# A change to a kernel

A Trainium2 kernel in raw Bass for eight cores. Each change is traced through the code before it is run; then its result is given, and at the end why.

## The inputs

From the reference program:

~~~python
kernel_name = 'mk_vit_tower_cls_d2_tok_img512_r4_559c61'
~~~

The reference program's inputs, by name, type and shape, before any split over the cores:

~~~text
x: float32 [8, 32, 32, 29]
cls_tok: float32 [1, 1, 128]
L0_tok_W: float32 [29, 128]
L0_attn_Wq: float32 [128, 512]
L0_attn_Wk: float32 [128, 512]
L0_attn_Wv: float32 [128, 1024]
L0_attn_Wo: float32 [1024, 128]
L0_attn_bo: float32 [128]
L0_attn_gamma: float32 [128]
L0_attn_beta: float32 [128]
L0_ffn_W_q: float32 [128, 1024]
L0_ffn_keys: float32 [8, 64, 2, 64]
L0_ffn_down_embed: float32 [16384, 128]
L0_ffn_up_embed: float32 [16384, 128]
L1_attn_kernel: float32 [3, 128, 128]
L1_ffn_r_w1: float32 [128, 32]
L1_ffn_r_b1: float32 [32]
L1_ffn_r_w2: float32 [32, 3]
L1_ffn_r_b2: float32 [3]
L1_ffn_wq0: float32 [128, 128]
L1_ffn_wk0: float32 [128, 128]
L1_ffn_wv0: float32 [128, 128]
L1_ffn_wo0: float32 [128, 128]
L1_ffn_wq1: float32 [128, 128]
L1_ffn_wk1: float32 [128, 64]
L1_ffn_wv1: float32 [128, 64]
L1_ffn_wo1: float32 [128, 128]
L1_ffn_wq2: float32 [128, 128]
L1_ffn_wk2: float32 [128, 16]
L1_ffn_wv2: float32 [128, 16]
L1_ffn_wo2: float32 [128, 128]
~~~

## The kernel

This version passes the check below. Parts that the changes do not touch are left out, as marked.

~~~python
import math
from contextlib import ExitStack
import numpy as np
import concourse.bass as bass
from concourse import mybir
FP32 = mybir.dt.float32
I32 = mybir.dt.int32
FR = mybir.dt.float32r
ALU = mybir.AluOpType
ACT = mybir.ActivationFunctionType
AX = mybir.AxisListType.X
CORES = 8
IMAGES = 2
SEQ = 1025
F = 29
D = 128
H0, K0 = 8, 64
NE_HEADS, NKEYS, DKEY, TOPK = 8, 64, 64, 16
H1, K1 = 8, 16
KV_OPTS = (8, 4, 1)
RH = D // 4
T = 114
NT = 9
SP = T * NT
CH = 342
NC = SP // CH
LAST = SEQ - (NT - 1) * T
BANK = 512
RUN = [TOPK // (i + 1) for i in range(TOPK)]
START = [sum(RUN[:i]) for i in range(TOPK)]
NCAND = sum(RUN)
SINGLES = next(i for i in range(TOPK) if RUN[i] == 1)
REMOVED = -3.0e38
UNITS = H0 * NT
CHUNKS = H0 * NC
STREAM = IMAGES * UNITS
ALL_CHUNKS = IMAGES * CHUNKS
RANK0 = 2048
LN_EPS = 1e-5
POST_EPS = 1e-6
MASKED = -1.0e9
PHASE = 3 * H0
PAIRS = STREAM // 6
STATS_SLOT = 1
RSTD_SLOT = STATS_SLOT + NT
NORM_SLOT = 22
TOKENS_SLOT = 33
SETUP_SLOTS = (25, 26, 28, 29, 31, 32)
OWN_KEYS = ((0, 1, 2, 3), (4, 5, 7, 8), (10, 11, 13, 14))
PEER_KEYS = 56
PEER_VALUES = 59
HIDDEN_STEP = 3
TOKENS_STEP = 1
LAST_SLOTS = 12
GELU_SLOT = 101
OWN_WEIGHTS = 126
OWN_WEIGHTS_T = (127, 128, 129)
OWN_EXPERTS = (130, 132, 133)
OWN_ADDS = (131, 133, 134)
OWN_RSTD = 135
OWN_NORM = (140, 141, 142)
OWN_TOKENS = (141, 142, 143)
STAGED = 3
GROUPS = IMAGES * NC
GROUPS_IN = 4
LOOKS_IN = 3 * GROUPS_IN
TILES = IMAGES * NT
POST_STEPS = 31
def block_of(cc):
    return cc // CHUNKS, cc % CHUNKS // H0, cc % H0
def post_slot(g):
    return PHASE * (g + 1) + 7
def look_slot(g):
    return post_slot(g) + 12
def tile_slot(lt):
    return look_slot(lt // 3) + 8 * (lt % 3)
def post_steps(slot, place):
    found = []
    for g in range(GROUPS - 1):
        k = 3 * (slot - post_slot(g)) + place
        found += [(g, k)] if 0 <= k < POST_STEPS else []
    return found
LOOK_AT = (2, 3, 4, 5, 6, 7, 9, 10, 11, 12, 14, 18)
POOL_AT = (7, 8, 13, 15)
SCALED = 12
def look_steps(slot):
    return [(lt, step) for lt in range(LOOKS_IN) for step in range(len(LOOK_AT)) if tile_slot(lt) + LOOK_AT[step] == slot]
def pool_steps(slot):
    return [(lt, step) for step in (3, 2, 0, 1) for lt in range(LOOKS_IN) if tile_slot(lt) + POOL_AT[step] == slot]
def look_exps(slot):
    return [lt for lt in range(LOOKS_IN) if slot == tile_slot(lt) + 9]
def lookahead_jobs():
    jobs = [(-1, 0, "k", 0, c) for c in range(NC)] + [(-1, 0, "q", 0, 0)] + [(-1, 0, "m", 0, c) for c in range(4)]
    for s in range(STREAM + LAST_SLOTS):
        if s % 3 == 0 and 0 <= s // 3 - 3 < ALL_CHUNKS:
            jobs.append((s, 0, "o", 0, s // 3 - 3))
        for p, slots in enumerate(OWN_KEYS):
            if s in slots[:NC]:
                jobs.append((s, 0, "k", p + 1, slots.index(s)))
            if s == slots[NC]:
                jobs.append((s, 0, "q", p + 1, 0))
        if s % 6 == 1 and 4 <= s // 6 + 1 < PAIRS:
            jobs.append((s, 0, "q", s // 6 + 1, 0))
        if s % 6 in (2, 4, 5) and 0 <= (s - PEER_KEYS) // 6 < 4:
            jobs.append((s, 0, "k", 4 + (s - PEER_KEYS) // 6, (2, 4, 5).index(s % 6)))
        if s < PHASE:
            jobs.append((s, 2, "v", s // 3, s % 3))
        if s % 3 != 1 and 0 <= s - PEER_VALUES < 3 * PHASE // 2:
            m = 2 * ((s - PEER_VALUES) // 3) + (s - PEER_VALUES) % 3
            jobs.append((s, 2, "v", H0 + m // 3, m % 3))
        if s in SETUP_SLOTS:
            jobs.append((s, 2, "w", 0, SETUP_SLOTS.index(s)))
        if 0 <= s - TOKENS_SLOT < NC:
            jobs.append((s, 2, "t", 0, s - TOKENS_SLOT))
        for g in range(GROUPS - 1):
            if s == look_slot(g) - 1:
                jobs.append((s, 2, "x", 0, g))
            if s == look_slot(g) + 1 and g < GROUPS_IN:
                jobs.append((s, 2, "d", 0, g))
        for kind, slots in (("e", OWN_WEIGHTS_T), ("u", OWN_EXPERTS), ("y", OWN_TOKENS)):
            if s in slots:
                jobs.append((s, 2, kind, 0, slots.index(s)))
        jobs += [(s, 2, "s", 0, 2 * lt + side) for lt in range(LOOKS_IN + 1) for side in range(2)
                 if s == tile_slot(lt) + 3 * side]
    return jobs
JOBS = lookahead_jobs()
FIRST_JOBS = sum(job[0] < 0 for job in JOBS)
def maxima(stage):
    p, c = stage // NC, stage % NC
    return [("max", g * NT + t, part) for g in (2 * p, 2 * p + 1) for t in range(3 * c, 3 * c + 3) for part in range(NC)]
def shift(stage, n):
    return [("shift", 2 * (stage // NC) + n, stage % NC)] if stage < STAGES2 else []
def slot_items(m):
    stages = [maxima(stage) for stage in range(STAGES2)] + [[], []]
    items = []
    if m < 0:
        for k, item in enumerate(stages[0]):
            items += [item] + ([("v", k // 6, 0)] if k % 6 == 5 else [])
        ahead = stages[1][:AHEAD]
        return items + ahead[:2] + shift(0, 0) + ahead[2:3] + shift(0, 1) + ahead[3:]
    stage, r = m // NT, m % NT
    if m < QUADS:
        own = stages[stage + 1][AHEAD + 2 * r:AHEAD + 2 * r + 2] if r < 7 else stages[stage + 2][2 * r - 14:2 * r - 12]
        items += [("score", 2 * m, 0)] + own[:1] + [("score", 2 * m + 1, 0)]
        items += (shift(stage + 1, 1) if r == 8 else []) + own[1:]
    if 1 <= m <= QUADS:
        items += [("values", m - 1, 0)]
    items += shift(stage + 1, 0) if r == 7 else []
    items += [("sum", n, 0) for n in range(STAGES2) if m == min(NT * (n + 1) + 2, QUADS + 1)]
    items += [("norm", n, 0) for n in range(STAGES2) if m == min(NT * (n + 1) + 3, QUADS + 1)]
    return items + [("out", c, 0) for c in range(NC) if m == min(NT * (NC + c + 1) + 4, QUADS + 1)]
AHEAD = 4
STAGES2 = 2 * NC
PASS1 = 4 * NT * 2
QUADS = 2 * NC * NT
PLAN = [item for m in range(-1, QUADS + 2) for item in slot_items(m)]
PAIRED = [item for item in PLAN if item[0] in ("max", "score")]
RING = [item for item in PLAN if item[0] not in ("max", "score", "values")]
BUILDS = [(kind, g, c) for g in range(4) for kind in "qk" for c in range(NC)]
BUILD_BANKS = 5
def through_ring(*item):
    return 1 + RING.index(item)
def paired_before(k, kind):
    return sum(item[0] == kind for item in PAIRED[:k])
def pair_banks(*item):
    return 2 * (PAIRED.index(item) % 3)
def jobs_at(slot, place):
    return [i for i, job in enumerate(JOBS) if job[:2] == (slot, place)]
def is_pair(job):
    return job[2] in "kq"
def pairs_before(i):
    return sum(is_pair(job) for job in JOBS[:i])
def projections_before(i):
    return sum(job[2] in "kqv" for job in JOBS[:i])
def job_of(kind, n, c):
    return next(i for i in range(len(JOBS)) if JOBS[i][2:] == (kind, n, c))
def moves_of(i):
    return 4 if JOBS[i][2] == "k" else 8
def moved_through(i):
    n = pairs_before(i)
    return 16 * sum(moves_of(k) for k in range(i + 1) if is_pair(JOBS[k]) and (n - pairs_before(k)) % STAGED == 0)
def job_bank(i):
    return i if i < FIRST_JOBS else 7
def vit_kernel(nc, x, cls_tok, W, Wq, Wk, Wv, Wo, bo, gamma, beta, W_q, keys, down, up, qkv,
               r_w1, r_b1, r_w2, r_b2, wq, wk, wv, wo, pe, out):
    ctx = ExitStack()
    with ctx:
        def sb(name, shape, dt=FP32):
            return ctx.enter_context(nc.sbuf_tensor(name, shape, dt))
        def signal(name):
            return ctx.enter_context(nc.semaphore(name))
        ps = ctx.enter_context(nc.psum_tensor("ps", [128, 8 * BANK], FP32))
        def banks(first, n, p, w):
            return ps[0:p, first * BANK:(first + n) * BANK].rearrange("p (n w) -> p n w", n=n)[:, :, 0:w]
        ident = sb("ident", [128, 128])
        sum_row = sb("sum_row", [128, 128])
        marks = sb("marks", [128, 3, 2, K1])
        mark = sb("mark", [128, 3])
        q_sign = sb("q_sign", [128, 1])
        k_sign = sb("k_sign", [128, 1])
        ones1 = sb("ones1", [1, 128])
        rank_i = sb("rank_i", [T, NT], I32)
        rank = sb("rank", [T, NT])
        base_ = sb("base", [128, NT, D])
        base = base_[0:T, :, :]
        w_tok = sb("w_tok", [F, D])
        w_k0 = sb("w_k0", [D, H0 * K0])
        w_q0 = sb("w_q0", [D, H0 * K0])
        w_vo = sb("w_vo", [D, H0, D])
        w_o0 = sb("w_o0", [D, H0, D])
        bo_t = sb("bo_t", [T, D])
        gamma_t = sb("gamma_t", [T, D])
        beta_t = sb("beta_t", [T, D])
        w_sim = sb("w_sim", [D, 2 * NE_HEADS * NKEYS])
        w_down = sb("w_down", [D, NCAND])
        w_up = sb("w_up", [NCAND, D])
        w_a1 = sb("w_a1", [D, 3, D])
        rw1 = sb("rw1", [D, RH])
        rb1 = sb("rb1", [RH, 1])
        rw2 = sb("rw2", [RH, 3])
# ... lines 221 to 232 left out
        wo_sel = sb("wo_sel", [128, 2, D])
# ... lines 234 to 262 left out
        def place(name, word, shape, dt=FP32):
            word = (word + 7) // 8 * 8
            words = (math.prod(shape[1:]) + 7) // 8 * 8
            assert word + words <= arena_words
            return nc.alloc_sbuf_tensor_at(name, shape, dt, offset=arena + 4 * word), word + words
# ... lines 268 to 286 left out
        p2 = big[0:T, o:o + 8 * CH].rearrange("p (r j q) -> p r j q", r=4, j=2)
        o = max(o + 8 * CH, 2 * SP + NT * D + 4 * SP)
        q_even, o = place("q_even", o, [T, 4, SP], FR)
        q_odd = nc.alloc_sbuf_tensor_at("q_odd", [T, 4, SP], FR, offset=nc.lookup_mloc(rings).addr)
# ... lines 291 to 309 left out
        def prob_of(n):
            return prob[:, n % 4, :, :]
# ... lines 312 to 327 left out
        STAGES = ("first", "lookup", "second", "argmin", "last")
# ... lines 329 to 401 left out
        ring_ps = signal("ring_ps")
        ring_read = signal("ring_read")
        max_ps = signal("max_ps")
        max_read = signal("max_read")
# ... lines 406 to 415 left out
        dve_seq = signal("dve_seq")
# ... lines 417 to 421 left out
        NLOAD = [0]
        NLATE = [0]
        LOOKS = 2 * LOOKS_IN
        block = ctx.enter_context(nc.Block())
        @block.sync
        def _(sp):
# ... lines 428 to 430 left out
            def load_image(b):
                xb = xs[b, :, :]
                sp.dma_start(xin[1:T, 0, :], xb[0:T - 1, :]).then_inc(x_loaded, 16)
                sp.dma_start(xin[:, 1:NT - 1, :], xb[T - 1:T * (NT - 1) - 1, :]
                             .rearrange("(t p) f -> p t f", p=T)).then_inc(x_loaded, 16)
                sp.dma_start(xin[0:LAST, NT - 1, :], xb[T * (NT - 1) - 1:SEQ - 1, :]).then_inc(x_loaded, 16)
# ... lines 437 to 440 left out
            def load(dst, src):
                NLOAD[0] += 16
                sp.dma_start(dst, src).then_inc(loaded, 16)
# ... lines 444 to 447 left out
            def load_late(dst, src):
                NLATE[0] += 16
                sp.dma_start(dst, src).then_inc(late_loaded, 16)
# ... lines 451 to 468 left out
            def move(i, dst, src, from_rows):
                n = pairs_before(i) % STAGED
                sp.dma_start(dst.bitcast(FP32), src[from_rows, n, :].bitcast(FP32)).then_inc(moved[n], 16)
            def move_keys(i, pair, c):
                if pair >= 4:
                    sp.wait_ge(score_ps, 2 * PHASE + 6 * (pair - 4) + 6)
                for j, rows in enumerate((low, high)):
                    to = (2 * pair % H0 + j, slice(CH * c, CH * (c + 1)))
                    move(i, k_all[low, to[0], to[1]], pair_high, rows)
                    move(i, k_all[high, to[0], to[1]], pair_rest, rows)
            def move_queries(i, pair):
                if pair >= 2:
                    sp.wait_ge(score_ps, 6 * (pair - 1))
                for j, rows in enumerate((low, high)):
                    for half in (low, high):
                        move(i, q_high[half, 2 * (pair % 2) + j, :], pair_high, rows)
                        move(i, q_rest[half, 2 * (pair % 2) + j, :], pair_rest, rows)
# ... lines 486 to 492 left out
            def load_routes():
                sp.wait_ge(routes_free, 1)
                for i, nkv in enumerate(KV_OPTS):
                    sp.dma_start(w_all[:, i, 0:D], wq[i]).then_inc(routes_loaded, 16)
                    for hh in range(H1):
                        kv = hh * nkv // H1
                        for first, w in ((D, wk), (2 * D, wv)):
                            sp.dma_start(w_all[:, i, first + K1 * hh:first + K1 * (hh + 1)],
                                         w[i][:, kv * K1:(kv + 1) * K1]).then_inc(routes_loaded, 16)
                        sp.dma_start(wo_all[32 * (hh % 4):32 * (hh % 4) + K1, i, hh // 4, :],
                                     wo[i][hh * K1:(hh + 1) * K1, :]).then_inc(routes_loaded, 16)
            def finish():
                for c in range(NC):
                    first, end = 3 * c, min(3 * c + 3, NT - 1)
                    sp.wait_ge(ring_read, through_ring("out", c, 0))
                    sp.dma_start(out[T * first:T * end, :].rearrange("(t p) d -> p t d", p=T),
                                 y[:, first:end, :]).then_inc(stored, 16)
                sp.dma_start(out[T * (NT - 1):SEQ, :], y[0:LAST, NT - 1, :]).then_inc(stored, 16)
# ... lines 511 to 513 left out
        ROUTE_LOADS = 16 * len(KV_OPTS) * (1 + 3 * H1)
        @block.gpsimd
        def _(pool):
# ... lines 517 to 536 left out
            def link(ins):
                done[0] += 1
                ins.then_inc(pool_seq, 1)
                pool.wait_ge(pool_seq, done[0])
# ... lines 541 to 559 left out
            def weigh(n):
                pool.wait_ge(marked, n + 1)
                pool.wait_ge(cexp_done, n + 1)
                marks_, w = left[:, n % 2, :, :], prob_of(n)
                link(nc.gpsimd.tensor_scalar(marks_, marks_, REMOVED, None, ALU.is_equal))
                nc.gpsimd.tensor_tensor(w, w, marks_, ALU.mult).then_inc(weighed, 1)
            def normalise_weights(n):
                pool.wait_ge(wsum_ready, n + 1)
                w = prob_of(n)
                over = look_over[:, n % 2, :].rearrange("p (g a) -> p g a", a=1)
                nc.gpsimd.tensor_tensor(w, w, over.broadcast_to([T, NE_HEADS, NCAND]),
                                        ALU.mult).then_inc(wnorm_ready, 1)
            def add_values(cc):
                image, c, _ = block_of(cc)
                sum_ = (xn if image else y)[:, 3 * c:3 * c + 3, :]
                pool.wait_ge(y_added, SCALED)
                pool.wait_ge(values_copied, cc - SCALED + 1)
                nc.gpsimd.tensor_tensor(sum_, sum_, value_sb, ALU.add).then_inc(values_added, 1)
            def stream():
                for s in range(STREAM + LAST_SLOTS + 8):
                    cc = s // 3 - 3
                    if s % 3 == 0 and SCALED <= cc < ALL_CHUNKS:
                        add_values(cc)
                    for lt, step in pool_steps(s):
                        if step < 2:
                            candidates(lt, (step,))
                        elif step == 2:
                            weigh(lt)
                        else:
                            normalise_weights(lt)
# ... lines 590 to 615 left out
            for k in range(2):
                pool.wait_ge(rs_part, k + 1)
                nc.gpsimd.partition_all_reduce(small[0:T, 4 + k:5 + k], small[0:T, 2 + k:3 + k], T,
                                               bass.bass_isa.ReduceOp.max).then_inc(rs_all, 1)
        @block.scalar
        def _(act):
            def copy(dst, src):
                return nc.scalar.activation(dst, src, ACT.Copy)
            def normed_T(k, dst, first):
                act.wait_ge(xnT_ps[k], 1)
                copy(dst[:].rearrange("p (c w) -> p c w", c=NC), banks(first, 3, D, CH)).then_inc(xnT_ready[k], 1)
            def summed_T(k, n):
                act.wait_ge(xnT_ps[k], 1)
                last_ = CH * (NC - 1)
                nc.scalar.activation(xnT[:, 0:last_].rearrange("p (c w) -> p c w", c=NC - 1), banks(0, NC - 1, D, CH),
                                     ACT.Copy, accum_out=token_sums[:, n, 0:1]).then_inc(xnT_ready[k], 1)
                nc.scalar.activation(xnT[:, last_:SEQ], ps[:, (NC - 1) * BANK:(NC - 1) * BANK + SEQ - last_],
                                     ACT.Copy, accum_out=token_sums[:, n, 1:2])
                copy(xnT[:, SEQ:SP], ps[:, (NC - 1) * BANK + SEQ - last_:(NC - 1) * BANK + CH]).then_inc(xnT_ready[k], 1)
            def patches(n):
                act.wait_ge(xT_ps, n)
                copy(xinT.rearrange("p (c w) -> p c w", c=NC), banks(0, 3, F, CH)).then_inc(xT_ready, 1)
            def sims_out(n):
                act.wait_ge(sim_ps, n + 1)
                if n >= 2:
                    act.wait_ge(top_ready, n - 1)
                copy(sims[:, n % 2, :], ps[0:T, 7 * BANK:8 * BANK]).then_inc(sim_sb, 1)
            def look_exp(n):
                act.wait_ge(logit_ready, n + 1)
                nc.scalar.activation(prob_of(n), prob_of(n), ACT.Exp).then_inc(cexp_done, 1)
            def look_hidden(g):
                act.wait_ge(hexp_ps, g + 1)
                tiles = hexp[:, g // NC, 3 * (g % NC):3 * (g % NC) + 3, :]
                copy(tiles.rearrange("p t c -> p (t c)"),
                     ps[0:T, 7 * BANK:7 * BANK + 3 * NCAND]).then_inc(hidden_sb, 1)
            def look_tokens(g):
                act.wait_ge(tokens_ps, NC + g + 1)
                c = g % NC
                copy(xnT_look[:, CH * c:CH * (c + 1)], ps[:, 7 * BANK:7 * BANK + CH]).then_inc(tokens_sb, 1)
            def gelu(n):
                act.wait_ge(hidden_sb, NC * (n + 1))
                nc.scalar.activation(hexp[:, n, :, :], hexp[:, n, :, :], ACT.Gelu).then_inc(gelu_done, 1)
            def weights_T(n):
                act.wait_ge(wexpT_ps, n)
                copy(wexpT.rearrange("p (c w) -> p c w", c=NC), banks(3, 3, NCAND, CH)).then_inc(wexpT_sb, 1)
            def stream():
                def values_out(cc):
                    at = 3 * cc % UNITS
                    act.wait_ge(over_sums_ready, cc - SCALED + 1)
                    act.wait_ge(oproj_done, cc + 1)
                    if cc > SCALED:
                        act.wait_ge(values_added, cc - SCALED)
                    for j in range(3):
                        last = nc.scalar.activation(value_sb[:, j, :], ps[0:T, 7 * BANK + j * D:7 * BANK + (j + 1) * D],
                                                    ACT.Copy, scale=rrec[:, at + j:at + j + 1])
                    last.then_inc(values_copied, 1)
# ... lines 672 to 764 left out
            def second_projections():
                act.wait_ge(q1_ps, 1)
                nc.scalar.activation(q1T.rearrange("p (c w) -> p c w", c=NC), banks(0, 3, D, CH),
                                     ACT.Copy, scale=0.125).then_inc(q1_act, 1)
                act.wait_ge(q1_ps, 2)
                copy(k1T.rearrange("p (c w) -> p c w", c=NC), banks(3, 3, D, CH)).then_inc(k1_ready, 1)
                act.wait_ge(q1_ps, 3)
                copy(v1.rearrange("p (c j) d -> p c (j d)", c=NC), banks(0, 3, T, 3 * D)).then_inc(q1_act, 1)
# ... lines 773 to 815 left out
            def result_chunk(gc):
                g, c = gc // NC, gc % NC
                act.wait_ge(pv3_quad, (gc + 1) * NT)
                copy(o2T[:, g, CH * c:CH * (c + 1)], ps[:, 6 * BANK:6 * BANK + CH]).then_inc(o3_sb, 1)
            def routed_attention():
                for m in range(QUADS + 1):
                    if m < QUADS:
                        kk = LAST if m % NT == NT - 1 else T
                        for n in (2 * m, 2 * m + 1):
                            act.wait_ge(s3_ps, n + 1)
                            if n >= 4:
                                act.wait_ge(pv3_quad, n // 2 - 1)
                            nc.scalar.activation(p2[0:kk, n % 4, :, :], banks(pair_banks("score", n, 0), 2, kk, CH),
                                                 ACT.Exp).then_inc(p3_ready, 1)
                    if m > 0 and m % NT == 0:
                        result_chunk(m // NT - 1)
            def load(dst, src):
                NLOAD[0] += 16
                act.dma_start(dst, src).then_inc(loaded, 16)
# ... lines 835 to 852 left out
        def _(dve):
# ... lines 854 to 862 left out
            def link(ins):
                done[0] += 1
                ins.then_inc(dve_seq, 1)
                dve.wait_ge(dve_seq, done[0])
            def stats_of(src):
                for t in range(NT):
                    last = nc.vector.bn_stats(stats[:, t, :], src[:, t, :])
                link(last)
            RSTD_STEPS = 12
            def counted(ins):
                done[0] += 1
                ins.then_inc(dve_seq, 1)
                return done[0]
# ... lines 876 to 891 left out
            def rstd(eps):
                for step in range(RSTD_STEPS):
                    link(rstd_step(step, eps))
            def rstd_of(src, eps):
                stats_of(src)
                rstd(eps)
            def normalise(dst, src, first=0, end=NT):
                for t in range(first, end):
                    last = nc.vector.tensor_scalar(dst[:, t, :], src[:, t, :], mv[:, t, 0:1],
                                                   rst[:, 0, t:t + 1], ALU.subtract, ALU.mult)
                return last
            def over_tiles(v):
                return v[:].rearrange("p (a n) -> p a n", a=1).broadcast_to([T, NT, D])
            def wide(v):
                return v[:].rearrange("p (c j) d -> p c (j d)", c=NC)
            def row_max(first, dst):
                return nc.vector.tensor_reduce(dst, ps[0:T, first:first + SEQ], axis=AX, op=ALU.max, negate=True)
            def beside_stream(s):
                if 0 <= s - STATS_SLOT < NT:
# ... lines 911 to 970 left out
                def of(v):
                    return v[:, first:end, :]
                def thrice(v):
                    return v[:].rearrange("p (a n) -> p a n", a=1).broadcast_to([T, 3, D])
# ... lines 975 to 1003 left out
            def stream():
                dve.wait_ge(loaded, NLOAD[0])
                nc.vector.tensor_tensor(y[:], xn[:], over_tiles(bo_t), ALU.add)
                def rest(i):
                    n = pairs_before(i) % STAGED
                    dve.wait_ge(high_done, projections_before(i) + 1)
                    nc.vector.tensor_tensor(pair_rest[:, n, :], ps[:, job_bank(i) * BANK:job_bank(i) * BANK + CH],
                                            pair_high[:, n, :].bitcast(FP32), ALU.subtract).then_inc(rest_done, 1)
# ... lines 1012 to 1014 left out
                for s in range(STREAM + LAST_SLOTS):
# ... lines 1016 to 1043 left out
                    if s < STREAM:
# ... lines 1045 to 1049 left out
                        nc.vector.tensor_tensor_reduce(
                            out=mring[:, s % 3, 0:SEQ], in0=ring[:, s % 2, 0:SEQ], in1=mring[:, s % 3, 0:SEQ],
                            scale=-1.0 / math.sqrt(K0), scalar=3.0e38, op0=ALU.add, op1=ALU.min,
                            accum_out=rowmax[:, s % UNITS:s % UNITS + 1]).then_inc(masked, 1)
                    for g, k in post_steps(s, 2):
                        post_step(g, k)
                    own_step(s, 2)
            def best_of_side(n, half):
                src = sims[:, n % 2, :].rearrange("p (g k) -> p g k", k=NKEYS)
                tt = top[:, n // 2 % 2, n % 2, :, :]
                if half == 0:
                    dve.wait_ge(sim_sb, n + 1)
                    for g in range(NE_HEADS):
                        last = nc.vector.max(tt[:, g, 0:8], src[:, g, :])
                    link(last)
                elif half == 1:
# ... lines 1066 to 1068 left out
                else:
                    for g in range(NE_HEADS):
                        last = nc.vector.max(tt[:, g, 8:16], src[:, g, :])
                    last.then_inc(top_ready, 1)
            def best_of_tile(t):
                after = [0, 0]
                for half in range(3):
                    for side in range(2):
# ... lines 1077 to 1083 left out
                        for g in range(NE_HEADS):
                            if half == 1:
                                last = nc.vector.match_replace(src[:, g, :], tt[:, g, 0:8], src[:, g, :], REMOVED)
                            else:
                                places = slice(4 * half, 4 * half + 8)
                                last = nc.vector.max(tt[:, g, places], src[:, g, :])
                        if half == 2:
                            last.then_inc(top_ready, 1)
# ... lines 1092 to 1095 left out
            def mark_best(n, step):
# ... lines 1097 to 1101 left out
                for g in range(NE_HEADS):
                    if step % 2 == 0:
                        last = nc.vector.max(best[:, n % 2, g, places], src[:, g, :])
                    else:
                        last = nc.vector.match_replace(left[:, n % 2, g, :], best[:, n % 2, g, places],
# ... lines 1107 to 1111 left out
            def weight_sums(n):
                dve.wait_ge(weighed, n + 1)
                link(nc.vector.reduce_sum(look_sum[:, n % 2, :], prob_of(n), axis=AX))
                nc.vector.reciprocal(look_over[:, n % 2, :], look_sum[:, n % 2, :]).then_inc(wsum_ready, 1)
            def over_heads(n):
                dve.wait_ge(wnorm_ready, n + 1)
                nc.vector.reduce_sum(wexp[:, n // NT, n % NT, :], prob_of(n).rearrange("p h c -> p c h"),
                                     axis=AX).then_inc(heads_added, 1)
            def look_step(n, step):
                if step < 6:
                    best_of_side(2 * n + step // 3, step % 3)
                elif step < 10:
                    mark_best(n, step - 6)
                elif step == 10:
                    weight_sums(n)
                else:
                    over_heads(n)
            def expert_weights(n):
                dve.wait_ge(gelu_done, n)
                dve.wait_ge(heads_added, n * NT)
                nc.vector.tensor_tensor(wexp[:, n - 1, :, :], wexp[:, n - 1, :, :], hexp[:, n - 1, :, :],
                                        ALU.mult).then_inc(wexp_ready, 1)
            def attend_max(s):
                dve.wait_ge(s1_ps, s + 1)
                row_max(0, rowmax[:, s:s + 1]).then_inc(s1_max, 1)
            def last_post_steps():
                best_of_tile(LOOKS_IN)
                for k in range(POST_STEPS):
                    post_step(GROUPS - 1, k)
                    if k == 8:
                        attend_max(0)
                    if 14 <= k < 30 and k % 4 == 2:
                        mark_best(LOOKS_IN, k // 4 - 3)
# ... lines 1145 to 1164 left out
            def both_cases():
                dve.wait_ge(p1T_ps, NT)
                dve.wait_ge(o1_read, NT)
                whole = both[:]
                link(nc.vector.tensor_tensor(whole, h[:], y[:], ALU.add))
                rstd_of(whole, LN_EPS)
                nc.vector.tensor_copy(mv_y[:], mv[:])
                link(nc.vector.tensor_copy(rst_y[:], rst[:, 0:1, :]))
            def select_case(keep):
                mean, rs = mv[:, :, 0], rst[:, 0, :]
                drop = small[0:T, 30:30 + NT]
                link(nc.vector.tensor_scalar(drop, keep, -1.0, 1.0, ALU.mult, ALU.add))
                nc.vector.tensor_tensor(mv_h[:, :, 0], mv_h[:, :, 0], drop, ALU.mult)
                nc.vector.tensor_tensor(rst_h[:, 0, :], rst_h[:, 0, :], drop, ALU.mult)
                nc.vector.tensor_tensor(mean, mv_y[:, :, 0], keep, ALU.mult)
                link(nc.vector.tensor_tensor(rs, rst_y[:, 0, :], keep, ALU.mult))
                nc.vector.tensor_tensor(mean, mean, mv_h[:, :, 0], ALU.add)
                link(nc.vector.tensor_tensor(rs, rs, rst_h[:, 0, :], ALU.add))
# ... lines 1183 to 1194 left out
                link(nc.vector.tensor_scalar(rs[0:LAST, NT - 1:NT], ps[0:LAST, 7 * BANK + NT - 1:7 * BANK + NT],
                                             -1.0, None, ALU.mult))
                nc.vector.reduce_max(small[0:T, 2:3], rs, axis=AX).then_inc(rs_part, 1)
                dve.wait_ge(rs_all, 1)
                link(nc.vector.scalar_tensor_tensor(eq, rs, small[0:T, 4:5], rank[:], ALU.is_equal, ALU.mult))
                nc.vector.reduce_max(small[0:T, 3:4], eq, axis=AX).then_inc(rs_part, 1)
                dve.wait_ge(rs_all, 2)
                link(nc.vector.tensor_scalar(keep, rank[:], small[0:T, 5:6], None, ALU.not_equal))
                select_case(keep)
                for t in range(NT):
                    last = nc.vector.scalar_tensor_tensor(h[:, t, :], y[:, t, :], keep[:, t:t + 1], h[:, t, :],
                                                          ALU.mult, ALU.add)
                link(last)
            def routed_setup():
                dve.wait_ge(xnT_ready[4], 2)
                nc.vector.tensor_scalar(small[:, 9:10], token_sums[:, 1, 0:1], token_sums[:, 1, 1:2], 1.0 / SEQ,
                                        ALU.add, ALU.mult).then_inc(mean_ready, 1)
                dve.wait_ge(r1_ps, 1)
                nc.vector.tensor_scalar(small[0:RH, 10:11], ps[0:RH, 6 * BANK:6 * BANK + 1], rb1[:], 0.0,
                                        ALU.add, ALU.max).then_inc(r1_ready, 1)
                dve.wait_ge(r2_ps, 1)
                lg, ex, oh = small[0:1, 13:16], small[0:1, 16:19], small[0:1, 50:53]
                link(nc.vector.tensor_tensor(lg, ps[0:1, 7 * BANK:7 * BANK + 3], rb2[:], ALU.add))
                link(nc.vector.reduce_max(small[0:1, 12:13], lg, axis=AX))
                nc.vector.tensor_scalar(lg, lg, small[0:1, 12:13], None, ALU.subtract).then_inc(route_in, 1)
                dve.wait_ge(route_exp, 1)
                link(nc.vector.reciprocal(small[0:1, 11:12], small[0:1, 19:20]))
                link(nc.vector.tensor_scalar(lg, ex, small[0:1, 11:12], None, ALU.mult))
                link(nc.vector.reduce_max(small[0:1, 12:13], lg, axis=AX))
                link(nc.vector.tensor_scalar(oh, lg, small[0:1, 12:13], None, ALU.is_equal))
                link(nc.vector.tensor_tensor(small[0:1, 54:55], oh[:, 0:1], oh[:, 1:2], ALU.mult))
                link(nc.vector.tensor_tensor(oh[:, 1:2], oh[:, 1:2], small[0:1, 54:55], ALU.subtract))
                link(nc.vector.tensor_tensor(small[0:1, 55:56], oh[:, 0:1], oh[:, 1:2], ALU.add))
                nc.vector.tensor_scalar(oh[:, 2:3], small[0:1, 55:56], -1.0, 1.0, ALU.mult,
                                        ALU.add).then_inc(onehot, 1)
                dve.wait_ge(onehot_ps, 1)
                link(nc.vector.tensor_copy(small[:, 57:60], ps[:, 6 * BANK:6 * BANK + 3]))
                def choose(dst, parts):
                    link(nc.vector.tensor_scalar(dst, parts[0], small[:, 57:58], None, ALU.mult))
                    for i in (1, 2):
                        link(nc.vector.scalar_tensor_tensor(dst, parts[i], small[:, 57 + i:58 + i], dst,
                                                            ALU.mult, ALU.add))
                dve.wait_ge(routes_loaded, ROUTE_LOADS)
                dve.wait_ge(thrice_zero, 1)
                choose(w_sel, [w_all[:, i, :] for i in range(3)])
                for n, scale in enumerate((1.0 / math.sqrt(K1), 1.0)):
                    src = w_sel[:, D * n:D * (n + 1)].rearrange("p (h a c) -> p h a c", h=H1, a=1)
                    last = nc.vector.tensor_scalar(w_thrice[:, n, :, 0:3, :], src.broadcast_to([D, H1, 3, K1]),
                                                   scale, None, ALU.mult)
                last.then_inc(wsel_ready, 1)
                for i, (kind, g, c) in enumerate(BUILDS):
                    dve.wait_ge(build_high, i + 1)
                    part = slice(CH * c, CH * (c + 1))
                    sign = q_sign if kind == "q" else k_sign
                    for dst, rows in zip(q_head, head_rows) if kind == "q" else [(k4, slice(0, T))]:
                        last = nc.vector.scalar_tensor_tensor(
                            dst[rows, g, part], qk_high[rows, "qk".index(kind), part].bitcast(FP32), sign[rows, :],
                            ps[rows, i % BUILD_BANKS * BANK:i % BUILD_BANKS * BANK + CH], ALU.mult, ALU.add)
                    last.then_inc(build_read, 1)
                for item in PLAN:
                    if item[0] == "max":
                        pair_max(*item[1:])
                    elif item in RING:
                        ring_step(*item)
                    if item == ("shift", 3, 0):
                        choose(wo_sel[:].rearrange("p g n -> p (g n)"),
                               [wo_all[:, i, :, :].rearrange("p g n -> p (g n)") for i in range(3)])
            over_sums = stage[0:T, 0:3 * 128]
            third_max = stage[0:T, SP + CH:SP + CH + NC * PASS1].rearrange("p (n c) -> p n c", c=NC)
            def stage_max(stage):
                p, c = stage // NC, stage % NC
                tiles = slice(6 * c, 6 * c + 6)
                def of(v):
                    return v[:].rearrange("p (g n) -> p g n", g=4)[:, 2 * p:2 * p + 2, tiles]
                thirds = third_max.rearrange("p (g n) c -> p g n c", g=4)[:, 2 * p:2 * p + 2, tiles, :]
                link(nc.vector.tensor_reduce(of(rowmax), thirds, axis=AX, op=ALU.min))
                link(nc.vector.tensor_copy(of(max_high), of(rowmax)))
                heads = mpad[:, 2 * p:2 * p + 2, 3 * c:3 * c + 3, :].rearrange("p g t (j m) -> p g (t j) m", j=2)
                nc.vector.tensor_copy(heads[:, :, :, 3 * K1], of(max_high).bitcast(FP32))
                nc.vector.tensor_tensor(heads[:, :, :, 3 * K1 + 1], of(rowmax), of(max_high).bitcast(FP32),
                                        ALU.subtract).then_inc(m_ready, 1)
            def pair_max(u, part):
                k = paired_before(PAIRED.index(("max", u, part)), "max")
                width = min(CH, SEQ - CH * part)
                dve.wait_ge(max_ps, k + 1)
                nc.vector.tensor_reduce(third_max[:, 2 * u:2 * u + 2, part],
                                        banks(pair_banks("max", u, part), 2, T, width), axis=AX, op=ALU.max,
                                        negate=True).then_inc(max_read, 1)
                g, t = u // NT, u % NT
                if (g % 2, t % 3, part) == (1, 2, NC - 1):
                    dve.wait_ge(max_read, k + 1)
                    stage_max(g // 2 * NC + t // 3)
            def ring_step(kind, n, c):
                r = RING.index((kind, n, c))
                dve.wait_ge(ring_ps, r + 1)
                bank = ps[:, 7 * BANK:8 * BANK]
                if kind == "v":
                    dve.wait_ge(pads_zero, 1)
                    nc.vector.tensor_copy(v2[:, 3 * n:3 * n + 3, :, 0:K1],
                                          bank[0:T, 0:3 * D].rearrange("p (t h c) -> p t h c", t=3, h=H1)
                                          ).then_inc(ring_read, 1)
                elif kind == "shift":
                    part = slice(CH * c, CH * (c + 1))
                    for q, rows in zip(q_head, head_rows):
                        last = nc.vector.tensor_tensor(q[rows, n, part], bank[rows, 0:CH],
                                                       q[rows, n, part].bitcast(FP32), ALU.add)
                    last.then_inc(ring_read, 1)
                elif kind == "sum":
                    over = small[0:T, 20:20 + 3 * 4]
                    nc.vector.reciprocal(over, bank[0:T, 0:3 * 4]).then_inc(ring_read, 1)
                    dve.wait_ge(ring_read, r + 1)
                    nc.vector.tensor_copy(over_sums.rearrange("p (n c) -> p n c", c=32),
                                          over.rearrange("p (n a) -> p n a", a=1).broadcast_to([T, 12, 32])
                                          ).then_inc(over_ready, 1)
                elif kind == "norm":
                    part = (slice(None), n // NC, slice(CH * (n % NC), CH * (n % NC + 1)))
                    nc.vector.tensor_tensor(o2T[part], o2T[part], bank[:, 0:CH], ALU.mult).then_inc(ring_read, 1)
                else:
                    tiles = (slice(None), slice(3 * n, 3 * n + 3), slice(None))
                    nc.vector.tensor_tensor(y[tiles].rearrange("p t d -> p (t d)"), bank[0:T, 0:3 * D],
                                            h[tiles].rearrange("p t d -> p (t d)"), ALU.add).then_inc(ring_read, 1)
            def first_tokens(dst, n):
                dve.wait_ge(tok_ready, n)
                nc.vector.tensor_tensor(wide(dst), banks(0, 3, T, 3 * D), wide(base), ALU.add).then_inc(tok_read, 1)
                dve.wait_ge(tok_read, n)
            dve.wait_ge(cls_loaded, 32)
            first_tokens(h, 1)
            rstd_of(h, LN_EPS)
            normalise(xn, h).then_inc(xn_ready[0], 1)
# ... lines 1324 to 1341 left out
        def _(pe_):
            def mm(out_, lhsT, rhs, start=True, stop=True):
                return nc.tensor.matmul(out_, lhsT, rhs, start=start, stop=stop)
# ... lines 1345 to 1368 left out
            def three_chunks(first, lhsT, rhs):
                for c in range(NC):
                    last = mm(ps[0:lhsT.shape[1], (first + c) * BANK:(first + c) * BANK + CH], lhsT,
                              rhs[:, CH * c:CH * (c + 1)])
                return last
            def tokens_T(src, width, first=0):
                for t in range(NT):
                    at = (first + t // 3) * BANK + (t % 3) * T
                    last = nc.tensor.transpose(ps[0:width, at:at + T], src[:, t, :], ident[0:T, 0:T])
                return last
            def by_token(first, xT_, rhs):
                for t in range(NT):
                    at = (first + t // 3) * BANK + (t % 3) * D
                    last = mm(ps[0:T, at:at + D], xT_[:, T * t:T * (t + 1)], rhs)
                return last
            def normed_T(k, first):
                pe_.wait_ge(xn_ready[k], 1)
                tokens_T(xn, D, first).then_inc(xnT_ps[k], 1)
                pe_.wait_ge(xnT_ready[k], 1 if k == 0 else 2)
            def patches(n):
                pe_.wait_ge(x_loaded, 48)
                pe_.sem_clear(x_loaded)
                tokens_T(xin, F).then_inc(xT_ps, 1)
                pe_.wait_ge(xT_ready, n)
                pe_.wait_ge(tok_w_loaded, 16)
                by_token(0, xinT, w_tok[:]).then_inc(tok_ready, 1)
            def similarities(n):
                t, side = n // 2 % NT, n % 2
                mm(ps[0:T, 7 * BANK:8 * BANK], xnT_look[:, T * t:T * (t + 1)],
                   w_sim[:, side * BANK:(side + 1) * BANK]).then_inc(sim_ps, 1)
            def expert_output(n):
                pe_.wait_ge(wexp_ready, n + 1)
                tokens_T(wexp[:, n, :, :], NCAND, 3).then_inc(wexpT_ps, 1)
                pe_.wait_ge(wexpT_sb, n)
                by_token(3, wexpT, w_up[:]).then_inc(eout_ps, 1)
            def fuse_weights(i, c):
                if c == 2:
                    pe_.wait_ge(fuse_sb, 2)
                first = job_bank(i) * BANK
                for n in range(4):
                    hh = 4 * (c % 2) + n
                    dst = ps[:, first + n * D:first + (n + 1) * D]
                    if c < 2:
                        last = nc.tensor.transpose(dst, w_vo[:, hh, :], ident[:])
                    else:
                        last = mm(dst, w_vT[:, hh, :], w_o0[:, hh, :])
                last.then_inc(fuse_ps, 1)
# ... lines 1416 to 1514 left out
                def wait_moved(i):
                    pe_.wait_ge(moved[pairs_before(i) % STAGED], moved_through(i))
# ... lines 1517 to 1567 left out
            def values(m):
# ... lines 1569 to 1571 left out
                if m == 0:
                    pe_.wait_ge(ring_read, through_ring("v", NC - 1, 0))
                if kt == 0 and gc >= 1:
                    pe_.wait_ge(o3_sb, gc)
# ... lines 1576 to 1580 left out
            def look_hidden(g):
                for j in range(3):
                    t = 3 * (g % NC) + j
                    at = 7 * BANK + j * NCAND
                    last = mm(ps[0:T, at:at + NCAND], xnT_look[:, T * t:T * (t + 1)], w_down[:])
                last.then_inc(hexp_ps, 1)
            def look_tokens(g):
                pe_.wait_ge(look_ready, g + 1)
                for j in range(3):
                    last = nc.tensor.transpose(ps[:, 7 * BANK + T * j:7 * BANK + T * (j + 1)],
                                               (y, xn)[g // NC][:, 3 * (g % NC) + j, :], ident[0:T, 0:T])
                last.then_inc(tokens_ps, 1)
            def more_similarities(n):
                pe_.wait_ge(sim_sb, n)
                similarities(n)
            def second_projections():
                pe_.wait_ge(xnT_ready[2], NC)
                three_chunks(0, w_a1[:, 0, :], xnT).then_inc(q1_ps, 1)
                three_chunks(3, w_a1[:, 1, :], xnT).then_inc(q1_ps, 1)
                pe_.wait_ge(q1_act, 1)
                by_token(0, xnT, w_a1[:, 2, :]).then_inc(q1_ps, 1)
                pe_.wait_ge(q1_act, 2)
# ... lines 1603 to 1663 left out
            def routed_setup():
                normed_T(4, 0)
                pe_.wait_ge(mean_ready, 1)
                mm(ps[0:RH, 6 * BANK:6 * BANK + 1], rw1[:], small[:, 9:10]).then_inc(r1_ps, 1)
                pe_.wait_ge(r1_ready, 1)
                mm(ps[0:1, 7 * BANK:7 * BANK + 3], small[0:RH, 10:11], rw2[:]).then_inc(r2_ps, 1)
                pe_.wait_ge(onehot, 1)
                mm(ps[:, 6 * BANK:6 * BANK + 3], ones1[:], small[0:1, 50:53]).then_inc(onehot_ps, 1)
                pe_.wait_ge(wsel_ready, 1)
                for i, (kind, g, c) in enumerate(BUILDS):
                    if i >= BUILD_BANKS:
                        pe_.wait_ge(build_read, i - BUILD_BANKS + 1)
                    w = w_thrice[:, "qk".index(kind), 2 * g:2 * g + 2, :, :].rearrange("p h r c -> p (h r c)")
                    mm(ps[:, i % BUILD_BANKS * BANK:i % BUILD_BANKS * BANK + CH], w,
                       xnT[:, CH * c:CH * (c + 1)]).then_inc(build_ps, 1)
                pe_.wait_ge(build_read, len(BUILDS))
                pe_.wait_ge(pads_zero, 1)
            def pair_free(k):
                if k >= 3 and PAIRED[k - 3][0] == "max":
                    pe_.wait_ge(max_read, paired_before(k - 2, "max"))
                elif k >= 3:
                    pe_.wait_ge(p3_ready, paired_before(k - 2, "score"))
            def pair_max(u, part):
                pair_free(PAIRED.index(("max", u, part)))
                g, t, first = u // NT, u % NT, pair_banks("max", u, part)
                for j in range(2):
                    at = (first + j) * BANK
                    last = mm(ps[0:T, at:at + CH], q_head[j][:, g, T * t:T * (t + 1)], k4[0:T, g, CH * part:CH * (part + 1)])
                last.then_inc(max_ps, 1)
            def pair_scores(n):
                gc, kt = n // 2 // NT, n // 2 % NT
                g, c, first = 2 * (gc // NC) + n % 2, gc % NC, pair_banks("score", n, 0)
                kk = LAST if kt == NT - 1 else T
                pair_free(PAIRED.index(("score", n, 0)))
                pe_.wait_ge(ring_read, through_ring("shift", g, c))
                for j in range(2):
                    at = (first + j) * BANK
                    last = mm(ps[0:kk, at:at + CH], k4[0:T, g, T * kt:T * kt + kk], q_head[j][:, g, CH * c:CH * (c + 1)])
                last.then_inc(s3_ps, 1)
            def ring_item(kind, n, c):
                r = RING.index((kind, n, c))
                if r >= 1:
                    pe_.wait_ge(ring_read, r)
                bank = ps[:, 7 * BANK:8 * BANK]
                if kind == "v":
                    for i in range(3):
                        t = 3 * n + i
                        last = mm(bank[0:T, D * i:D * (i + 1)], xnT[:, T * t:T * (t + 1)], w_sel[:, 2 * D:3 * D])
                elif kind == "shift":
                    pe_.wait_ge(m_ready, n // 2 * NC + c + 1)
                    for i in range(3):
                        last = nc.tensor.transpose(bank[:, T * i:T * (i + 1)], mpad[:, n, 3 * c + i, :], ident[0:T, 0:T])
                elif kind == "sum":
                    pe_.wait_ge(o3_sb, n + 1)
                    heads = sum_row[:].rearrange("p (j c) -> p j c", c=32)[:, :, 0]
                    for i in range(3):
                        t = 3 * (n % NC) + i
                        last = mm(bank[0:T, 4 * i:4 * i + 4], o2T[:, n // NC, T * t:T * (t + 1)], heads)
                elif kind == "norm":
                    pe_.wait_ge(over_ready, n + 1)
                    for i in range(3):
                        last = nc.tensor.transpose(bank[:, T * i:T * (i + 1)], stage[0:T, 128 * i:128 * (i + 1)],
                                                   ident[0:T, 0:T])
                else:
                    pe_.wait_ge(ring_read, through_ring("norm", NC + n, 0))
                    for i in range(3):
                        t = 3 * n + i
                        for g in range(2):
                            last = mm(bank[0:T, D * i:D * (i + 1)], o2T[:, g, T * t:T * (t + 1)], wo_sel[:, g, :],
                                      start=(g == 0), stop=(g == 1))
                last.then_inc(ring_ps, 1)
            def routed_attention():
                for item in PLAN:
                    if item[0] == "max":
                        pair_max(*item[1:])
                    elif item[0] == "score":
                        pair_scores(item[1])
                    elif item[0] == "values":
                        values(item[1])
                    else:
                        ring_item(*item)
            pe_.wait_ge(pool_setup, 2)
            patches(1)
            pe_.wait_ge(tok_read, 1)
            patches(2)
            normed_T(0, 3)
            pe_.wait_ge(tok_read, 2)
            pe_.wait_ge(loaded, NLOAD[0])
            stream()
            second_projections()
            look_and_attend()
            expert_output(1)
            row_sums()
            routed_setup()
            routed_attention()
_INS = ['x', 'cls_tok', 'L0_tok_W', 'L0_attn_Wq', 'L0_attn_Wk', 'L0_attn_Wv', 'L0_attn_Wo', 'L0_attn_bo',
        'L0_attn_gamma', 'L0_attn_beta', 'L0_ffn_W_q', 'L0_ffn_keys', 'L0_ffn_down_embed', 'L0_ffn_up_embed',
        'L1_attn_kernel', 'L1_ffn_r_w1', 'L1_ffn_r_b1', 'L1_ffn_r_w2', 'L1_ffn_r_b2', 'L1_ffn_wq0', 'L1_ffn_wk0',
        'L1_ffn_wv0', 'L1_ffn_wo0', 'L1_ffn_wq1', 'L1_ffn_wk1', 'L1_ffn_wv1', 'L1_ffn_wo1', 'L1_ffn_wq2',
        'L1_ffn_wk2', 'L1_ffn_wv2', 'L1_ffn_wo2']
def position_table():
    position = np.arange(2 * (SEQ - 1), dtype=np.float32)[:, None]
    div_term = np.exp(np.arange(0, D, 2, dtype=np.float32) * (-math.log(10000.0) / D))
    pe = np.zeros((2 * (SEQ - 1), D), dtype=np.float32)
    pe[:, 0::2] = np.sin(position * div_term)
    pe[:, 1::2] = np.cos(position * div_term)
    table = np.zeros((SP, D), np.float32)
    table[1:SEQ] = pe[:SEQ - 1]
    return table
def kernel(**inputs):
    import concourse.bacc as bacc
    from concourse.bass_utils import run_bass_kernel_spmd
    nc = bacc.Bacc("TRN2", target_bir_lowering=False, num_devices=CORES, dynamic_dma_scratch_size=1024)
    arrays, aps = {}, {}
    for name in _INS + ['position_table']:
        a = position_table() if name == 'position_table' else np.ascontiguousarray(inputs[name])
        arrays[f"in_{name}"] = a
        shape = (IMAGES,) + a.shape[1:] if name == 'x' else a.shape
        aps[name] = nc.dram_tensor(f"in_{name}", shape, mybir.dt.from_np(a.dtype), kind="ExternalInput").ap()
    out = nc.dram_tensor("out", (SEQ, D), FP32, kind="ExternalOutput").ap()
    a = [aps[n] for n in _INS]
    last = a[19:]
    vit_kernel(nc, *a[:19], [last[0], last[4], last[8]], [last[1], last[5], last[9]],
               [last[2], last[6], last[10]], [last[3], last[7], last[11]], aps['position_table'], out)
    x = arrays["in_x"]
    cores = [{**arrays, "in_x": np.ascontiguousarray(x[[c, 0]])} for c in range(CORES)]
    r = run_bass_kernel_spmd(nc, cores, core_ids=list(range(CORES)))
    return np.stack([r.results[c]["out"] for c in range(CORES)])
~~~

## The check

Each version is built for the chip and then run in the instruction-level simulator with its race detector on. The run must end, and the outputs must be finite and agree with the reference within bounds. A version can fail by a data race, a semaphore race, a deadlock, NaN or inf, wrong values, a read of memory that it has not written, or a refusal by the build. The simulator fills memory that was never written with NaN and refuses most reads of bytes that still belong to an earlier tile. The race detector takes semaphore waits and drains, with what follows from them, as order. Queue order serves between TensorE's matmuls and transposes, except in the row-tile case below; on another engine it does not order a compute instruction's write after an earlier compute instruction's read, whatever the distance. It also counts as data races, when nothing orders them, two engines on one PSUM bank and 32-partition quadrant, reads included; two matmuls from different row tiles of one tiling mode into one bank and quadrant; and two Pool instructions in which different Q7 cores both read or both write the same 16 partitions, the cores being counted from each operand's start partition. A wait on an engine's compute instruction covers its earlier compute instructions. Most reads of SBUF or PSUM bytes last written under another tensor's name are refused, padding included.

## Change 1, to the kernel above

~~~diff
--- before.py
+++ after.py
@@ -148,11 +148,12 @@
     items += shift(stage + 1, 0) if r == 7 else []
     items += [("sum", n, 0) for n in range(STAGES2) if m == min(NT * (n + 1) + 2, QUADS + 1)]
     items += [("norm", n, 0) for n in range(STAGES2) if m == min(NT * (n + 1) + 3, QUADS + 1)]
-    return items + [("out", c, 0) for c in range(NC) if m == min(NT * (NC + c + 1) + 4, QUADS + 1)]
+    return items + [("out", c, 0) for c in range(NC) if m == OUT_SLOTS[c]]
 AHEAD = 4
 STAGES2 = 2 * NC
 PASS1 = 4 * NT * 2
 QUADS = 2 * NC * NT
+OUT_SLOTS = (QUADS - 8, QUADS - 4, QUADS + 1)
 PLAN = [item for m in range(-1, QUADS + 2) for item in slot_items(m)]
 PAIRED = [item for item in PLAN if item[0] in ("max", "score")]
 RING = [item for item in PLAN if item[0] not in ("max", "score", "values")]
@@ -1256,7 +1257,7 @@
                         pair_max(*item[1:])
                     elif item in RING:
                         ring_step(*item)
-                    if item == ("shift", 3, 0):
+                    if item == ("shift", 3, NC - 1):
                         choose(wo_sel[:].rearrange("p g n -> p (g n)"),
                                [wo_all[:, i, :, :].rearrange("p g n -> p (g n)") for i in range(3)])
             over_sums = stage[0:T, 0:3 * 128]
~~~

### Trace

1. Hunks.
- `slot_items`: the slot test of the "out" items becomes `m == OUT_SLOTS[c]`. It touches PLAN and RING order, bank 7, `ring_ps`, `ring_read`.
- New `OUT_SLOTS = (QUADS - 8, QUADS - 4, QUADS + 1)`.
- Vector `routed_setup`: `choose(wo_sel...)` now follows `("shift", 3, NC - 1)`. It touches `wo_sel`, `wo_all`, `small[:, 57:60]`, `dve_seq`.

2. Slots. QUADS = 2·3·9 = 54. The old slots were min(9·4+4, 55) = 40, 49 and min(58, 55) = 55. The new ones are 46, 50, 55. `OUT_SLOTS` is assigned before the PLAN comprehension calls `slot_items`, so the name resolves. m runs from -1 to 55, so each out item still occurs once; the early return at m < 0 is unaffected.

3. Does each out follow its norm? Norm n stands at min(9(n+1)+3, 55): n=3 at 39, n=4 at 48, n=5 at 55. Out 0 at 46 follows 39, out 1 at 50 follows 48, and out 2 at 55 comes after the norm list in the same slot. `pe_.wait_ge(ring_read, through_ring("norm", NC + n, 0))` therefore names an earlier ring position each time, and no cycle arises there.

4. Do both engines still agree on the ring? TensorE and VectorE both walk PLAN, and `r` comes from `RING.index` on both. Every ring step increments `ring_ps` and `ring_read` once. `finish()` uses `through_ring("out", c, 0)`, recomputed from the same list. The counts stay matched.

5. Where is the new trigger? `shift(stage + 1, 1)` is issued at r == 8. ("shift", 3, 2) needs stage index 5, so stage 4, m = 4·9+8 = 44. The old trigger, index 3, was m = 26. Vector's order is `ring_step("shift", 3, 2)`, whose `last.then_inc(ring_read, 1)` fires, and only then the three linked operations of `choose` on `wo_sel`.

6. What ring items lie between slot 44 and out 0? Sum slots are 11, 20, 29, 38, 47, 55; norm slots are 12, 21, 30, 39, 48, 55. At m = 44, after the shift, come max items (if any) and values 43. At 45: scores 90, 91, values 44. At 46: scores 92, 93, values 45, out 0. RING thus reads ..., ("shift", 3, 2), ("out", 0, 0).

7. Does out 0's wait cover `choose`? In `ring_item`, `pe_.wait_ge(ring_read, r)` with r = index of out 0 is met by the increment of shift (3, 2) itself. That increment precedes `choose`, so it covers no write of `wo_sel`. The norm wait, for slot 39, is weaker still. The matmul then reads `wo_sel[:, g, :]`.

8. Could a max item give the order instead? The last maxima list is `stages[5]`, 18 entries: four ahead, then two per slot for r = 0..6 of stage 4, ending at m = 42. At m = 43 and 44 the slices come from `stages[6]`, which is empty. VectorE therefore does nothing after `choose` until it waits on `ring_ps` for out 0. No `max_read` increment follows it in time.

9. Could ScalarE carry the order? `pair_free` for scores 90 to 93 waits on `p3_ready`, which ScalarE raises after `s3_ps` and `pv3_quad`, both raised on TensorE's side as printed. `pair_scores` waits on `through_ring("shift", g, c)`, at most shift (3, 2) again. `o3_sb` follows `pv3_quad`. None depends on `choose`. Its link increments `dve_seq`, waited on in the printed lines by VectorE only. Parts of `values` are left out; its printed waits are `ring_read` through the v items and `o3_sb`.

10. How did the old order close? With `choose` at m = 26, later steps, such as the shifts at 34 and 35, raised `ring_read` after it, and out 0 at 40 waited through them. A wait on a later Vector instruction covers the earlier ones. The new positions lose that for out 0. Out 1 waits through norm 4, whose Vector steps follow `choose`, so only out 0 is exposed.

11. Other effects. The "sum" step of group 4 writes `small[0:T, 20:32]`, apart from columns 57 to 59. Its copy into `stage` follows norm 3's `ring_ps`. The operands of `choose` are unchanged SBUF tensors, so legality does not change.

12. Weighing. The pacing of two slots of scores probably lets `choose` finish in practice, so values might be right, but no semaphore path runs from the last `wo_sel` write to out 0's matmul. The overview of the Trainium skill describes engines as independent and synchronised only through semaphores. The forecast is a data race on `wo_sel` between VectorE's write and TensorE's read, found on every schedule.

Verdict before the run: it fails with a data race (chance of passing: 4 in 100).

### Result

The version failed with a data race.

~~~text
RaceCondition: Single-core race (core 0)
READ(wo_sel) without proper synchronization with prior op WRITE(wo_sel) which is DVE instruction #2805, but this READ is only synchronized with DVE instructions through #2802.
Prior Instruction I-7381 : DVE TensorScalarPtr wait:S[dve_seq]>=594 out=[dt.float32@wo_sel_set:[[256, 128], [1, 256]]] in=[dt.float32@routes_set+1664:[[1920, 128], [1, 256]], dt.float32@small_set+59:[[64, 128], [1, 1]], dt.float32@wo_sel_set:[[256, 128], [1, 256]]] op0=AluOpType.mult reverse0=False op1=AluOpType.add reverse1=False apply_transpose=False is_tensor_scalar_addr=False is_scalar_tensor_tensor=True is_tensor_tensor_scan=False negate_second_output=False  update:S[dve_seq]++1
Current Instruction I-12821 :  PE Matmult wait:S[ring_read]>=21 out=[dt.float32@ps_set+3584:[[4096, 114], [1, 128]]] in=[dt.float32@wo_sel_set:[[256, 128], [1, 128]], dt.float32@big_49_set+2304:[[17424, 128], [1, 114]]] start_tensor_calc=True stop_tensor_calc=False tile_size=(128, 128) tile_position=(0, 0) 
~~~

## Trying a fix

Step 7 found this: Vector #2802 ends `ring_step("shift", 3, 2)`, and #2805, reading `small+59`, ends `choose`. Out 0's displayed `ring_read>=21` is the norm wait. The repair puts `choose` before that shift's increment, which out 0 already waits for.

~~~diff
--- before.py
+++ after.py
@@ -1254,11 +1254,11 @@
                     last.then_inc(build_read, 1)
                 for item in PLAN:
+                    if item == ("shift", 3, NC - 1):
+                        choose(wo_sel[:].rearrange("p g n -> p (g n)"),
+                               [wo_all[:, i, :, :].rearrange("p g n -> p (g n)") for i in range(3)])
                     if item[0] == "max":
                         pair_max(*item[1:])
                     elif item in RING:
                         ring_step(*item)
-                    if item == ("shift", 3, NC - 1):
-                        choose(wo_sel[:].rearrange("p g n -> p (g n)"),
-                               [wo_all[:, i, :, :].rearrange("p g n -> p (g n)") for i in range(3)])
             over_sums = stage[0:T, 0:3 * 128]
             third_max = stage[0:T, SP + CH:SP + CH + NC * PASS1].rearrange("p (n c) -> p n c", c=NC)
~~~

The shift's `ring_read` increment now follows all three linked writes of `wo_sel`, so out 0's first wait covers them. No count, slot or ring position changes. `choose` waits only for its own `dve_seq` links, already loaded routes and the finished setup, so no cycle arises. The remaining risk is a second fault from the moved out items that this race hid; the printed norm waits and bank handoffs speak against one. Chance of passing: 94 in 100.

The patched version passed the check.

The run confirms that the patch cures the race; it was not run on a chip. It gives up an overlap: score 91, which waits for shift (3, 2) but does not read `wo_sel`, now also waits behind `choose`. The forecast's "waits only for its own `dve_seq` links, already loaded routes" is false in part: the body of `choose` waits only through `link`; the `routes_loaded` wait stands earlier.

## Why change 1 failed

By the check's text a wait on an engine's compute instruction covers its earlier compute instructions, not what follows it. In the passing kernel `choose` ran in slot 26, and the ring steps in slots 29 to 39 raised `ring_read` after it. The overview of the Trainium skill says unsynchronised access between engines is a real hazard, so a chip could read unfinished `wo_sel`. Whether timing hides it is not run.

The trace in hindsight. The forecast was right, by the right cause; steps 7 and 8 decided it, and both hold. One phrase in step 9 overstates: `s3_ps` is raised in a printed line, but the line that raises `pv3_quad` is left out, so "both raised on TensorE's side as printed" holds for the first only. The failing run settles that nothing in the left-out part of `values` supplied an order, which step 9 had left open. Step 12's "probably lets `choose` finish" is a guess about timing that no run shows. Step 10's remark that out 1 was covered through norm 4 holds. The patched version leaves out 0 in slot 46, so it is the place of `choose` before the shift's increment that gives the order there.

To carry over. When a side computation on one engine, or its consumer on another, is moved (here 18 slots later and 6 slots later), count the semaphore values the consumer waits for, directly or through a third engine, and check that at least one of the increments reaching them comes from the last write or from a later compute instruction or drain of the writing engine.
